# A change to a kernel

A Trainium2 kernel in raw Bass. Each change is traced through the code before it is run; then its result is given, and at the end why.

## The kernel

This version passes the check below. Parts that the changes do not touch are left out, as marked.

~~~python
from contextlib import ExitStack
import concourse.bass as bass
from concourse import mybir
P = 128
ALU = mybir.AluOpType
ACT = mybir.ActivationFunctionType
AX = mybir.AxisListType
F32 = mybir.dt.float32
F32R = mybir.dt.float32r
BF16 = mybir.dt.bfloat16
F16 = mybir.dt.float16
I32 = mybir.dt.int32
RING = 4
AHEAD = 2
# ... lines 15 to 18 left out
EPS = 1e-5
HEADS = 16
FEATURE_MAJOR = 5
FFN_JOBS = [("gate_up", 0), ("gate_up", 1), ("gate_up", 2), ("down", 0), ("down", 1)]
def gnn_ffn(nc, x, weights, bias_cols, bo, edge_cols, edge_rows, type_weights, clips, w_gate_up, w_down, out):
    N, F = x.shape
    NT = N // P
    KT = F // P
    HALF = F // 2
    D = F // HEADS
    EC = edge_cols.shape[2]
    SPAN = P // 2
    IT = w_gate_up.shape[0] // 2
    I = w_down.shape[2]
    SCALE = float(D) ** -0.5
# ... lines 34 to 38 left out
    with ExitStack() as ctx:
        def sb(name, shape, dt, stack=ctx):
            return stack.enter_context(nc.sbuf_tensor(name, shape, dt))
        def sem(name):
            return ctx.enter_context(nc.semaphore(name))
        bank = [ctx.enter_context(nc.psum_tensor(f"bank{b}", [P, 512], F32)) for b in range(8)]
        rows = sb("rows", [P, NT, F], F32)
        raw = [sb(f"raw{r}", [P, F], F32) for r in range(RING)]
        w_hi = [sb(f"w_hi{r}", [P, F], F32R) for r in range(RING)]
        w_lo = [sb(f"w_lo{r}", [P, F], F32R) for r in range(RING)]
        mask = sb("mask", [P, NT, N], F32)
        gate_upT = sb("gate_upT", [P, KT, 2, IT * P], BF16)
        with ExitStack() as early:
            classes = sb("classes", [P, NT, N], I32, early)
        downT = sb("downT", [P, IT, F], BF16)
        ident = sb("ident", [P, P], F32)
        ident_b = sb("ident_b", [P, P], BF16)
        ones = sb("ones", [P, P], F32)
        bias = sb("bias", [P, 6, KT], F32)
# ... lines 58 to 64 stand in the diff
        type_w = sb("type_w", [P, 5, 4], F32)
        clip = sb("clip", [P, 4, 2], F32)
        gate_up_scale = sb("gate_up_scale", [P, IT, 2], F32)
        down_scale = sb("down_scale", [P, KT], F32)
        q_inv = sb("q_inv", [P, 4], F32)
        extremes = sb("extremes", [P, NT, 2, 2], F32)
        top = sb("top", [P, 24], F32)
        act_scale = sb("act_scale", [P, 2, IT], F32)
        with ExitStack() as early:
            key_parts = sb("key_parts", [P, 2, 192], I32, early)
# ... lines 75 to 77 left out
            edge_i = sb("edge_i", [P, 3, EC], I32, early)
            edge_f = sb("edge_f", [P, 3, EC], F32, early)
            code = sb("code", [P, 3, EC], F32, early)
            place = sb("place", [P, EC], I32, early)
# ... lines 82 to 94 left out
        k2_hi = sb("k2_hi", [P, KT, N], F32R)
        k2_lo = sb("k2_lo", [P, KT, N], F32R)
        q2_hi = sb("q2_hi", [P, KT, N], F32R)
        q2_lo = sb("q2_lo", [P, KT, N], F32R)
        with ExitStack() as late:
            normed2 = sb("normed2", [P, NT, F], F32, late)
            ffn_out = sb("ffn_out", [P, NT, F], F32, late)
        xT_hi = sb("xT_hi", [P, KT, N], F32R)
        xT_lo = sb("xT_lo", [P, KT, N], F32R)
        v2_hi = xT_hi[:].rearrange("p a b -> p (a b)").rearrange("p (m f) -> p m f", m=NT)
        v2_lo = xT_lo[:].rearrange("p a b -> p (a b)").rearrange("p (m f) -> p m f", m=NT)
        with ExitStack() as early:
            normed = sb("normed", [P, NT, F], F32, early)
# ... lines 108 to 116 stand in the diff
        x_landed = [sem(f"x_landed{m}") for m in range(NT)]
        consts_landed = sem("consts_landed")
        edges_landed = sem("edges_landed")
# ... lines 120 to 122 left out
        ident_ready = sem("ident_ready")
        edge_consts = sem("edge_consts")
# ... lines 125 to 128 left out
        dead_ready = sem("dead_ready")
        hot_ready = sem("hot_ready")
# ... lines 131 to 141 stand in the diff
        xT_ready = sem("xT_ready")
        hi_split = sem("hi_split")
        lo_split = sem("lo_split")
# ... lines 145 to 152 left out
        v2_hi_ready = sem("v2_hi_ready")
        v2_ready = sem("v2_ready")
        scores_done = sem("scores_done")
        scored = sem("scored")
        exp_ready = sem("exp_ready")
# ... lines 158 to 167 left out
        norm2_ready = sem("norm2_ready")
        norm2_turned = sem("norm2_turned")
# ... lines 170 to 185 left out
        out_first = sem("out_first")
        out_second = sem("out_second")
# ... lines 188 to 193 stand in the diff
            return slice(0, P), slice(4 * c, 4 * c + 4), slice(m * P, (m + 1) * P)
        def chunk(p, g, r, j):
# ... lines 196 to 200 left out
        def _(sp):
            for m in range(NT):
# ... lines 203 to 208 stand in the diff
                    sp.wait_ge(lo_split, g * RING + (r + 1 - RING))
                    sp.dma_start(raw[r][:], weights[bass.ds(g * RING + r, 1)].rearrange("a p f -> (a p) f")) \
                        .then_inc(w_landed[r], 16)
            for m in range(NT):
                for h in range(2):
                    s = slice(h * HALF, (h + 1) * HALF)
                    sp.wait_ge((out_first, out_second)[h], m + 1)
                    sp.dma_start(out.rearrange("(m p) f -> p m f", p=P)[:, m, s], rows[:, m, s]).then_inc(stored, 16)
            sp.wait_ge(stored, 16 * NT * 2)
        @block.gpsimd
        def _(pool):
            steps = [0]
            def step(ins):
# ... lines 222 to 247 stand in the diff
                pool.tensor_tensor(rows[:, m, :], rows[:, m, :], bo_all[:], ALU.add).then_inc(residual_ready, 1)
            def load_ffn(j):
# ... lines 250 to 252 left out
                if kind == "gate_up":
                    for g in range(2):
                        pool.dma_start(ffn_raw[:, g * F:(g + 1) * F], w_gate_up[2 * t + g]).then_inc(ffn_landed, 16)
# ... lines 256 to 260 left out
            def ffn_integers(j):
                width, tiles = (F, 2) if FFN_JOBS[j][0] == "gate_up" else (I, 4)
                pool.wait_ge(ffn_scaled, j + 1)
                for g in range(tiles):
                    s = slice(g * width, (g + 1) * width)
                    step(pool.tensor_scalar(ffn_raw[:, s], ffn_raw[:, s], q_inv[:, g:g + 1], ROUND, ALU.mult, ALU.add))
                if j:
                    pool.wait_ge(ffn_turned, j)
                s = slice(0, tiles * width)
                pool.tensor_scalar(ffn_int[:, s], ffn_raw[:, s], -ROUND, 1.0, ALU.add, ALU.mult) \
                    .then_inc(ffn_rounded, 1)
# ... lines 272 to 285 stand in the diff
                    load_ffn(j + 1)
            for h in range(HEADS):
                for m in range(NT):
                    pool.wait_ge(inv_ready, NT * h + m + 1)
                    pool.tensor_scalar(probs[h % 2][:, m, :], probs[h % 2][:, m, :], row_inv[:, h % 2, m:m + 1], 1.0,
                                       ALU.mult, ALU.mult).then_inc(probs_ready, 1)
            pool.wait_ge(scored, NT * HEADS)
            for t in range(KT):
                pool.tensor_scalar(diagonals[:, t * P:(t + 1) * P], ident[:], down_scale[:, t:t + 1], 1.0,
                                   ALU.mult, ALU.mult).then_inc(diagonals_ready, 1)
            for n in range(2 * NT):
                at = piece(n)
                pool.wait_ge(x_clipped, n + 1)
                pool.tensor_scalar(xqT[at], turned[at], -ROUND, 1.0, ALU.add, ALU.mult).then_inc(xq_ready, 1)
# ... lines 300 to 304 left out
        def _(pe):
            def three(out_ap, a_hi, a_lo, b_hi, b_lo, first, last):
                pe.matmul(out_ap, a_hi, b_hi, start=first, stop=False)
                pe.matmul(out_ap, a_hi, b_lo, start=False, stop=False)
                return pe.matmul(out_ap, a_lo, b_hi, start=False, stop=last)
            pe.sem_inc(unit_done, RING)
            pe.sem_inc(y_ready, RING)
            pe.sem_inc(hot_used, HOT_RING)
            pe.wait_ge(ident_ready, 1)
# ... lines 314 to 324 stand in the diff
                    yield bank[MASK_BANK[m]][:, 0:N], loop_code[:], loops[:, m, :]
            def project(p):
                src_hi, src_lo = (xT_hi, xT_lo) if p % 2 == 0 else (yT_hi, yT_lo)
                if p == 0:
                    pe.wait_ge(xT_ready, 2 * NT)
                with pe.Fori(0, GROUPS) as g:
                    for r in range(RING):
                        u = unit(p, g, r)
                        pe.wait_ge(lo_split, u + 1)
# ... lines 334 to 340 left out
                        mm.then_inc(unit_done, 1)
                        if p in (1, 2):
                            for j in range(HOT_CHUNKS):
# ... lines 344 to 348 left out
                                mm.then_inc(hot_used, 1)
            def turn_ffn(j):
                kind, t = FFN_JOBS[j]
                pe.wait_ge(ffn_rounded, j + 1)
                if kind == "gate_up":
                    for g, b in enumerate((4, 7)):
                        if t == 0 and b == 7:
                            pe.wait_ge(classes_ready, 2)
                        into = bank[b][:].bitcast(BF16)
                        for k in range(KT):
                            mm = pe.transpose(into[:, k * P:(k + 1) * P],
                                              ffn_int[:, g * F + k * P:g * F + (k + 1) * P], ident_b[:])
                else:
                    for it in range(IT):
                        into = bank[4 if it < 2 else 7][:].bitcast(BF16)
                        w = min(P, I - it * P)
                        for q in range(4):
                            c = (4 * (it % 2) + q) * P
# ... lines 367 to 372 stand in the diff
            pe.matmul(bank[4][64:64 + SPAN, 0:EC], overridden[64:64 + EC, :], ident_b[64:64 + EC, 64:64 + EC],
                      start=True, stop=True).then_inc(dead_ready, 1)
            pe.wait_ge(edge_consts, 1)
# ... lines 376 to 379 left out
            for into, codes, places in loops_half():
                mm = pe.matmul(into, codes, places, start=False, stop=True)
            mm.then_inc(mask_summed, 1)
# ... lines 383 to 389 left out
            pe.wait_ge(classes_ready, 2 * NT)
            for h in range(2):
                for r in range(RING):
                    pe.wait_ge(lo_split, unit(5, h, r) + 1)
                    for b in range(2):
# ... lines 395 to 398 left out
                        for m in range(NT):
                            if h == 0 and k == 0:
                                pe.wait_ge(y_ready, 4 * KT + RING + m + 1 + RING)
                            n = slice(m * P, (m + 1) * P)
                            mm = three(bank[V2_BANKS[h][m]][:], yT_hi[:, k, n], yT_lo[:, k, n],
                                       w_hi[r][:, s], w_lo[r][:, s], k == 0, k == KT - 1)
                            if k == KT - 1 and m < NT - 1:
                                mm.then_inc(v2_done, 1)
# ... lines 407 to 422 stand in the diff
                else:
                    pe.wait_ge(v2_ready, 2 * NT)
                    pe.wait_ge(ffn_ready, 10)
                for m in range(NT):
                    pe.wait_ge(probs_ready, NT * h + m + 1)
                    for c in range(NT):
                        mm = pe.transpose(bank[3 + c][:, m * P:(m + 1) * P], probs[h % 2][:, m, c * P:(c + 1) * P],
                                          ident[:])
                mm.then_inc(probs_turned, 1)
            def values(h):
# ... lines 433 to 440 left out
                mm.then_inc(values_done, 1)
            def output_unit(r):
                pe.wait_ge(lo_split, unit(6, 0, r) + 1)
                for b in range(2):
                    k = 2 * r + b
                    pe.wait_ge(o_ready, 2 * k + 2)
                    s = slice(b * HALF, (b + 1) * HALF)
                    for m in range(NT):
                        n = slice(m * P, (m + 1) * P)
                        mm = three(bank[m][:], yT_hi[:, k, n], yT_lo[:, k, n], w_hi[r][:, s], w_lo[r][:, s],
                                   k == 0, k == KT - 1)
# ... lines 452 to 463 stand in the diff
            turn_probs(HEADS - 1)
            output_unit(1)
            values(HEADS - 1)
            output_unit(2)
            output_unit(3)
            pe.wait_ge(o_ready, HEADS)
            pe.wait_ge(diagonals_ready, KT)
            for t in range(KT):
                mm = pe.matmul(bank[6 + t // 4][:, t % 4 * P:(t % 4 + 1) * P], ones[:], diagonals[:, t * P:(t + 1) * P],
                               start=True, stop=True)
            mm.then_inc(spread_done, 1)
            pe.wait_ge(pT_ready, NT * HEADS)
            for m in range(NT):
                n = slice(m * P, (m + 1) * P)
                for k in range(KT):
                    if m == 0 and k % 2 == 0:
                        pe.wait_ge(lo_split, unit(6, 1, k // 2) + 1)
                    s = slice(k % 2 * HALF, (k % 2 + 1) * HALF)
                    mm = three(bank[3 + m][:], yT_hi[:, k, n], yT_lo[:, k, n], w_hi[k // 2][:, s], w_lo[k // 2][:, s],
                               k == 0, k == KT - 1)
                mm.then_inc(wo_done, 1)
            def top_as_row(n):
                pe.wait_ge(top_ready, n + 1)
                pe.transpose(bank[7][0:1, 0:P], top[:, n:n + 1], ident[:]).then_inc(top_row, 1)
            def spread_top(n):
                pe.wait_ge(top_one, n + 1)
# ... lines 490 to 505 stand in the diff
                    for k in range(KT):
                        if g == 0 and t == 0 and k % 4 == 0:
                            pe.wait_ge(xq_ready, 2 * NT if k else NT)
                        mm = pe.matmul(bank[GATE_UP_BANKS[g][t]][:, 0:N], gate_upT[:, k, g, t * P:(t + 1) * P],
                                       xqT[:, k, :], start=(k == 0), stop=(k == KT - 1))
                    mm.then_inc(gate_up_done, 1)
            top_as_row(1)
            spread_top(1)
            for m in range(NT):
                for h in range(2):
# ... lines 516 to 521 left out
                    mm.then_inc(down_done, 1)
        @block.scalar
        def _(act):
            def head(p, g, r):
                n = (r + AHEAD) % RING
                groups = g + (p * GROUPS + (r + AHEAD) // RING)
                act.wait_ge(w_landed[n], groups * 16 + 16)
                act.wait_ge(unit_done, unit(p, g, r) + (AHEAD + 1))
                act.activation(w_hi[n][:], raw[n][:], ACT.Copy).then_inc(hi_split, 1)
# ... lines 531 to 547 stand in the diff
            act.wait_ge(act_step, 1)
            act.activation(type_w[:, 2, :], type_w[:, 1, :], ACT.Exp, scale=-1.0).then_inc(act_step, 1)
            act.wait_ge(act_step, 2)
            act.activation(type_w[:, 3, :], type_w[:, 2, :], ACT.Ln, bias=1.0).then_inc(softplus_exp, 1)
            def project(p):
                dst = (yT_hi, q2_hi, yT_hi, k2_hi, yT_hi)[p]
                with act.Fori(0, GROUPS) as g:
                    for r in range(RING):
                        head(p, g, r)
                        act.wait_ge(unit_done, unit(p, g, r) + (1 + RING))
                        act.activation(dst[:, bass.ds(g * RING + r, 1), :].rearrange("p a n -> p (a n)"),
                                       bank[r][:, 0:N], ACT.Identity,
                                       bias=bias[:, p, bass.ds(g * RING + r, 1)]).then_inc(y_hi_ready, 1)
            def take_ffn(j):
                kind, t = FFN_JOBS[j]
                act.wait_ge(ffn_turned, j + 1)
                into = bank[4][:].bitcast(BF16)
                if kind == "gate_up":
                    ins = act.activation(gate_upT[:, :, 0, t * P:(t + 1) * P], into.rearrange("p (k i) -> p k i", k=KT),
                                         ACT.Copy)
                else:
# ... lines 569 to 574 stand in the diff
            take_ffn(0)
            project(3)
            take_ffn(1)
            project(4)
            take_ffn(2)
            act.wait_ge(mask_ready, 1)
            for h in range(2):
                for r in range(RING):
                    head(5, h, r)
                for m in range(NT):
                    if m < NT - 1:
                        act.wait_ge(v2_done, 2 * h + m + 1)
                    else:
                        act.wait_ge(unit_done, unit(5, h, RING - 1) + 1 + RING)
# ... lines 589 to 602 stand in the diff
                    act.activation(pT_hi[:, c, :], bank[3 + c][:, 0:N], ACT.Copy).then_inc(pT_hi_ready, 1)
            def output_head(h):
                a = slice(h % 2 * D, (h % 2 + 1) * D)
# ... lines 606 to 615 stand in the diff
                if i >= 2:
                    output_head(i - 2)
            for r in range(2, RING + AHEAD):
                head(6, r // RING, r % RING)
# ... lines 620 to 630 stand in the diff
            for t in range(IT):
                act.wait_ge(gate_up_done, t + 1)
                act.activation(gate_s[:, t, :], bank[GATE_UP_BANKS[0][t]][:, 0:N], ACT.Sigmoid,
                               scale=act_scale[:, 0, t:t + 1]).then_inc(gate_sigmoid, 1)
        @block.vector
        def _(dve):
            steps = [0]
            def step(ins):
                ins.then_inc(dve_step, 1)
                steps[0] += 1
                dve.wait_ge(dve_step, steps[0])
            def f32(ap):
                return ap.bitcast(F32)
            def tail(p, g, r):
# ... lines 645 to 675 stand in the diff
                                          op0=ALU.mult, op1=ALU.add))
            dve.sem_inc(compared, 1)
            def project(p):
                dst_lo = (yT_lo, q2_lo, yT_lo, k2_lo, yT_lo)[p]
                dst_hi = (yT_hi, q2_hi, yT_hi, k2_hi, yT_hi)[p]
                with dve.Fori(0, GROUPS) as g:
                    for r in range(RING):
# ... lines 683 to 691 left out
                        dve.scalar_tensor_tensor(out=dst_lo[:, c, :].rearrange("p a n -> p (a n)"), in0=bank[r][:, 0:N],
                                                 scalar=bias[:, p, c], in1=f32(dst_hi[:, c, :].rearrange("p a n -> p (a n)")),
                                                 op0=ALU.add, op1=ALU.subtract).then_inc(y_ready, 1)
            def one_hots(p, g, r, j):
# ... lines 696 to 700 left out
                dve.tensor_scalar(dst_hot[b][:], count[:], edge_f[:, 1, c], None, ALU.is_equal).then_inc(hot_ready, 1)
            def find_doubles(g, r):
                w = SPAN // KT
                at = g * (RING * w) + r * w
                n = g * (2 * RING) + 2 * r
                own = keys[:, bass.ds(at, w)].unsqueeze(2).to_broadcast([P, w, P - 1])
                later = bass.AP(keys, at + 1, [[keys.shape[1], P], [1, w], [1, P - 1]])
                dve.wait_ge(compared, n + 1)
# ... lines 709 to 714 stand in the diff
                if kind == "gate_up":
                    view, scale = ffn_raw[:].rearrange("p (t f) -> p t f", t=2), gate_up_scale[:, t, :]
                else:
                    view = ffn_raw[:, 0:4 * I].rearrange("p (t i) -> p t i", t=4)
                    scale = down_scale[:, 4 * t:4 * t + 4]
                n = view.shape[1]
                step(dve.tensor_reduce(scale, view, AX.X, ALU.max, apply_absolute_value=True))
                step(dve.tensor_scalar(scale, scale, 1e-30, 1.0 / QMAX, ALU.max, ALU.mult))
                dve.reciprocal(q_inv[:, 0:n], scale).then_inc(ffn_scaled, 1)
            def take_ffn(j):
                kind, t = FFN_JOBS[j]
                dve.wait_ge(ffn_turned, j + 1)
                into = bank[7][:].bitcast(BF16)
                if kind == "gate_up":
                    ins = dve.tensor_copy(gate_upT[:, :, 1, t * P:(t + 1) * P], into.rearrange("p (k i) -> p k i", k=KT))
                else:
# ... lines 731 to 751 stand in the diff
            ffn_scales(0)
            project(2)
            dve.wait_ge(mask_summed, 1)
            for m in range(NT):
                sums = bank[MASK_BANK[m]][:, 0:N]
                dve.tensor_scalar(classes[:, m, :], sums.bitcast(I32), 3 << 23, 64 << 23, ALU.bitwise_and,
                                  ALU.bitwise_or).then_inc(classes_ready, 1)
                dve.tensor_scalar(mask[:, m, :], sums, 0.0, NO_EDGE, ALU.is_equal, ALU.mult).then_inc(classes_ready, 1)
# ... lines 760 to 771 stand in the diff
            project(4)
# ... lines 773 to 791 stand in the diff
                    dve.wait_ge(scores_done, NT * h + m + 1)
                    if h >= 2:
                        dve.wait_ge(probs_turned, h - 1)
                    dve.tensor_tensor_reduce(out=probs[b][:, m, :], in0=bank[m][:, 0:N], in1=mask[:, m, :],
                                             scale=-SCALE, scalar=3.0e38, op0=ALU.add, op1=ALU.min,
                                             accum_out=neg_max[:, b, m:m + 1]).then_inc(scored, 1)
            def inverse_sums(h, tiles):
                b = h % 2
# ... lines 800 to 805 stand in the diff
                    dve.tensor_tensor(pT_lo[:, c, :], bank[3 + c][:, 0:N], f32(pT_hi[:, c, :]), ALU.subtract) \
                        .then_inc(pT_ready, 1)
            def output_tail(h):
                a = slice(h % 2 * D, (h % 2 + 1) * D)
                dve.wait_ge(o_hi_ready, h + 1)
# ... lines 811 to 829 stand in the diff
                    if h == 0 and m == NT - 1:
                        dve.wait_ge(unit_done, unit(6, 0, RING - 1) + 1 + RING)
# ... lines 832 to 834 left out
                    step(dve.tensor_tensor_reduce(out=rows[:, m, s], in0=bank[3 * h + m][:], in1=rows[:, m, s], scale=1.0,
                                                  scalar=-3.0e38, op0=ALU.add, op1=ALU.max,
                                                  accum_out=extremes[:, m, h, 0:1]))
# ... lines 838 to 853 stand in the diff
            def scale_from_top(n):
                dve.wait_ge(top_all, n + 1)
                step(dve.tensor_scalar(top[:, 4 + n:5 + n], bank[6][:, n:n + 1], clip[:, 3, n:n + 1], 1.0 / QMAX,
                                       ALU.mult, ALU.mult))
                dve.reciprocal(top[:, 6 + n:7 + n], top[:, 4 + n:5 + n]).then_inc(quant_ready, 1)
# ... lines 859 to 869 stand in the diff
            step(ins)
            for n in range(2 * NT):
# ... lines 872 to 905 left out
def kernel(x, src, dst, edge_type_5, L0_gnn_edge_type_weights, L0_gnn_wq, L0_gnn_bq, L0_gnn_wk, L0_gnn_bk, L0_gnn_wv,
# ... lines 907 to 911 left out
    N, F = x.shape
    KT = F // P
    EC = src.shape[0] // P
# ... lines 915 to 920 left out
        tiles = -(-w.shape[0] // P)
# ... lines 922 to 947 left out
~~~

## The check

Each version is built for the chip and then run in the instruction-level simulator with its race detector on. The run must end, and the outputs must be finite and agree with the reference within bounds. A version can fail by a data race, a semaphore race, a deadlock, NaN or inf, wrong values, a read of memory that it has not written, or a refusal by the build. The simulator fills memory that was never written with NaN and refuses most reads of bytes that still belong to an earlier tile.

## Change 1, to the kernel above

~~~diff
--- before.py
+++ after.py
@@ -58,7 +58,7 @@
         bo_all = sb("bo_all", [P, F], F32)
         stats = sb("stats", [P, NT, 2, 6], F32)
         mean_var = sb("mean_var", [P, NT, 2], F32)
-        newton = sb("newton", [P, 5, NT], F32)
+        newton = sb("newton", [P, 6, NT], F32)
         neg_max = sb("neg_max", [P, 2, NT], F32)
         row_sum = sb("row_sum", [P, 2, NT], F32)
         row_inv = sb("row_inv", [P, 2, NT], F32)
@@ -108,9 +108,9 @@
         yT_hi = sb("yT_hi", [P, KT, N], F32R)
         yT_lo = sb("yT_lo", [P, KT, N], F32R)
         with ExitStack() as early:
+            picked = [sb(f"picked{b}", [P, NT, N], F32, early) for b in range(2)]
             ffn_raw = sb("ffn_raw", [P, 2 * F], F32, early)
             ffn_int = sb("ffn_int", [P, 2 * F], BF16, early)
-            picked = sb("picked", [P, NT, N], F32, early)
         probs = [sb(f"probs{b}", [P, NT, N], F32) for b in range(2)]
         pT_hi = sb("pT_hi", [P, NT, N], F32R)
         pT_lo = sb("pT_lo", [P, NT, N], F32R)
@@ -131,11 +131,15 @@
         hot_used = sem("hot_used")
         mask_summed = sem("mask_summed")
         classes_ready = sem("classes_ready")
+        picked_ready = sem("picked_ready")
+        picked_used = sem("picked_used")
+        keys_cleared = sem("keys_cleared")
+        codes_ready = sem("codes_ready")
         softplus_exp = sem("softplus_exp")
-        type_w_ready = sem("type_w_ready")
         mask_ready = sem("mask_ready")
         var_ready = sem("var_ready")
         root_ready = sem("root_ready")
+        std_ready = sem("std_ready")
         norm_ready = sem("norm_ready")
         norm_turned = sem("norm_turned")
         xT_hi_ready = sem("xT_hi_ready")
@@ -188,6 +192,7 @@
         stored = sem("stored")
         MASK_BANK = (7, 5, 6)
         GATE_UP_BANKS = ((0, 1, 2), (3, 4, 5))
+        TURN_ORDER = (0, 1, 3, 4, 2, 5)
         V2_BANKS = ((0, 1, 2), (5, 6, 3))
         def piece(n):
             c, m = n // NT, n % NT
@@ -203,6 +208,11 @@
                 sp.dma_start(rows[:, m, :], x.rearrange("(m p) f -> p m f", p=P)[:, m, :]).then_inc(x_landed[m], 16)
             for r in range(RING):
                 sp.dma_start(raw[r][:], weights[r]).then_inc(w_landed[r], 16)
+            sp.dma_start(edge_i[:], edge_cols.rearrange("a p c -> p a c")).then_inc(edges_landed, 16)
+            sp.wait_ge(keys_cleared, 1)
+            for a in range(2):
+                sp.dma_start(key_parts[0:EC, a, 0:P], edge_rows[a]).then_inc(edges_landed, 16)
+                sp.dma_start(key_parts[64:64 + EC, a, 0:SPAN], edge_rows[a][:, SPAN:P]).then_inc(edges_landed, 16)
             with sp.Fori(1, UNITS // RING) as g:
                 for r in range(RING):
                     sp.wait_ge(hi_split, g * RING + (r + 1 - RING))
@@ -222,26 +232,38 @@
                 ins.then_inc(pool_step, 1)
                 steps[0] += 1
                 pool.wait_ge(pool_step, steps[0])
-            pool.dma_start(type_w[:, 0, :], type_weights.partition_broadcast(P)).then_inc(consts_landed, 16)
-            pool.dma_start(clip[:, 0, :], clips.partition_broadcast(P)).then_inc(consts_landed, 16)
-            pool.dma_start(bias[:], bias_cols).then_inc(consts_landed, 16)
             step(pool.memset(ones[:], 1.0))
             step(pool.affine_select(out=ident[:], in_=ones[:], compare_op=ALU.is_equal, fill=0.0, base=0,
                                     pattern=[[-1, P]], channel_multiplier=1))
             pool.tensor_copy(ident_b[:], ident[:]).then_inc(ident_ready, 1)
-            pool.wait_ge(ident_ready, 1)
-            step(pool.memset(key_parts[:], -1))
-            pool.dma_start(edge_i[:], edge_cols.rearrange("a p c -> p a c")).then_inc(edges_landed, 16)
-            for a in range(2):
-                pool.dma_start(key_parts[0:EC, a, 0:P], edge_rows[a]).then_inc(edges_landed, 16)
-                pool.dma_start(key_parts[64:64 + EC, a, 0:SPAN], edge_rows[a][:, SPAN:P]).then_inc(edges_landed, 16)
+            pool.memset(key_parts[:], -1).then_inc(keys_cleared, 1)
+            pool.dma_start(type_w[:, 0, :], type_weights.partition_broadcast(P)).then_inc(consts_landed, 16)
+            pool.dma_start(clip[:, 0, :], clips.partition_broadcast(P)).then_inc(consts_landed, 16)
+            pool.dma_start(bias[:], bias_cols).then_inc(consts_landed, 16)
+            for u in range(AHEAD):
+                pool.wait_ge(hi_split, u + 1)
+                pool.tensor_tensor(w_lo[u][:], raw[u][:], w_hi[u][:].bitcast(F32), ALU.subtract).then_inc(lo_split, 1)
             pool.dma_start(bo_all[:], bo.partition_broadcast(P)).then_inc(bo_landed, 16)
             step(pool.iota(count[:], [[1, N]], base=0, channel_multiplier=0, allow_small_or_imprecise_dtypes=True))
             step(pool.iota(place[:], [[4, EC]], base=32, channel_multiplier=0))
+            step(pool.tensor_scalar(place[:], place[:], 2.0 ** 23, 1.0, ALU.mult, ALU.mult))
+            pool.wait_ge(ident_ready, 1)
             step(pool.memset(loops[:], 0.0))
             for m in range(NT):
                 step(pool.tensor_copy(loops[:, m, m * P:(m + 1) * P], ident_b[:]))
             pool.tensor_scalar(loop_code[:], ident_b[:], 2.0 ** -97, 1.0, ALU.mult, ALU.mult).then_inc(edge_consts, 1)
+            pool.wait_ge(edges_landed, 16 * 5)
+            step(pool.tensor_copy(edge_f[:], edge_i[:]))
+            kinds = edge_f[:, 2, :]
+            for v, c in ((1.0, 1.0), (2.0, 2.0), (3.0, 4.0)):
+                to = code[:, 0, :] if v == 1.0 else code[:, 1, :]
+                step(pool.tensor_scalar(to, kinds, v, c, ALU.is_equal, ALU.mult))
+                if v != 1.0:
+                    step(pool.tensor_tensor(code[:, 0, :], code[:, 0, :], to, ALU.add))
+            for v, o in ((4.0, ALU.is_ge), (0.0, ALU.is_equal)):
+                step(pool.tensor_scalar(code[:, 1, :], kinds, v, 8.0, o, ALU.mult))
+                step(pool.tensor_tensor(code[:, 0, :], code[:, 0, :], code[:, 1, :], ALU.add))
+            pool.tensor_tensor(code[:, 0, :], code[:, 0, :], place[:].bitcast(F32), ALU.mult).then_inc(codes_ready, 1)
             pool.wait_ge(norm_ready, NT)
             pool.wait_ge(bo_landed, 16)
             for m in range(NT):
@@ -272,14 +294,13 @@
             load_ffn(0)
             ffn_integers(0)
             load_ffn(1)
-            pool.wait_ge(classes_ready, 2 * NT)
-            pool.wait_ge(type_w_ready, 1)
             for j in range(4):
-                step(pool.tensor_scalar(picked[:], classes[:].bitcast(F32), 2.0 ** (j - 63), type_w[:, 4, j:j + 1], ALU.is_equal, ALU.mult))
-                last = pool.tensor_tensor(mask[:], mask[:], picked[:], ALU.add)
-                if j < 3:
-                    step(last)
-            last.then_inc(mask_ready, 1)
+                pool.wait_ge(picked_ready, j + 1)
+                if j:
+                    pool.wait_ge(picked_used, j)
+                pool.tensor_tensor(mask[:], mask[:], picked[j % 2][:], ALU.add).then_inc(picked_used, 1)
+            pool.wait_ge(picked_used, 4)
+            pool.sem_inc(mask_ready, 1)
             for j in range(1, len(FFN_JOBS)):
                 ffn_integers(j)
                 if j < len(FFN_JOBS) - 1:
@@ -314,11 +335,9 @@
             for n in range(2 * NT):
                 m, c = n // 2, n % 2
                 pe.wait_ge(norm_ready, m + 1)
-                if n >= 4:
-                    pe.wait_ge(xT_ready, n - 3)
                 for j in range(4):
                     k = 4 * c + j
-                    mm = pe.transpose(bank[n % 4][:, j * P:(j + 1) * P], normed[:, m, k * P:(k + 1) * P], ident[:])
+                    mm = pe.transpose(bank[2 + n][:, j * P:(j + 1) * P], normed[:, m, k * P:(k + 1) * P], ident[:])
                 mm.then_inc(norm_turned, 1)
             def loops_half():
                 for m in range(NT):
@@ -367,6 +386,16 @@
                             mm = pe.transpose(into[0:w, c:c + P], ffn_int[:, q * I + it * P:q * I + it * P + w],
                                               ident_b[:])
                 mm.then_inc(ffn_turned, 1)
+            def scores(h):
+                a, c = slice(h % 2 * D, (h % 2 + 1) * D), h // 2
+                for m in range(NT):
+                    if h:
+                        pe.wait_ge(scored, NT * (h - 1) + m + 1)
+                    else:
+                        pe.wait_ge(v2_ready, m + 1)
+                    n = slice(m * P, (m + 1) * P)
+                    three(bank[m][:, 0:N], q2_hi[a, c, n], q2_lo[a, c, n], k2_hi[a, c, :], k2_lo[a, c, :],
+                          True, True).then_inc(scores_done, 1)
             project(0)
             pe.wait_ge(compared, 2 * KT + 1)
             pe.matmul(bank[4][0:SPAN, 0:EC], overridden[0:EC, :], ident_b[0:EC, 0:EC], start=True, stop=True)
@@ -407,16 +436,8 @@
                     mm.then_inc(unit_done, 1)
                 pe.wait_ge(ffn_ready, 6 + 2 * h)
                 turn_ffn(3 + h)
-            def scores(h):
-                a, c = slice(h % 2 * D, (h % 2 + 1) * D), h // 2
-                for m in range(NT):
-                    if h:
-                        pe.wait_ge(scored, NT * (h - 1) + m + 1)
-                    else:
-                        pe.wait_ge(v2_ready, m + 1)
-                    n = slice(m * P, (m + 1) * P)
-                    three(bank[m][:, 0:N], q2_hi[a, c, n], q2_lo[a, c, n], k2_hi[a, c, :], k2_lo[a, c, :],
-                          True, True).then_inc(scores_done, 1)
+                if h == 0:
+                    scores(0)
             def turn_probs(h):
                 if h:
                     pe.wait_ge(pT_ready, NT * h)
@@ -452,12 +473,11 @@
                         if k == KT - 1 and m < NT - 1:
                             mm.then_inc(wo_done, 1)
                 mm.then_inc(unit_done, 1)
-            for i in range(HEADS):
+            for i in range(1, HEADS):
                 scores(i)
                 if i >= 2:
                     values(i - 2)
-                if i >= 1:
-                    turn_probs(i - 1)
+                turn_probs(i - 1)
             values(HEADS - 2)
             pe.wait_ge(scored, NT * HEADS)
             output_unit(0)
@@ -490,16 +510,16 @@
                 pe.matmul(bank[6][:, n:n + 1], ones[0:1, :], top[0:1, 2 + n:3 + n], start=True, stop=True) \
                     .then_inc(top_all, 1)
             pe.wait_ge(spread_ready, 2)
-            top_as_row(0)
-            for n in range(2 * NT):
+            for n in TURN_ORDER:
                 c, m = n // NT, n % NT
-                if c == 0:
-                    pe.wait_ge(norm2_ready, m + 1)
+                if n == 2:
+                    top_as_row(0)
+                pe.wait_ge(norm2_ready, m + 1)
                 for j in range(4):
                     k = 4 * c + j
                     mm = pe.transpose(bank[n][:, j * P:(j + 1) * P], normed2[:, m, k * P:(k + 1) * P], ident[:])
                 mm.then_inc(norm2_turned, 1)
-                if n == 0:
+                if n == 2:
                     spread_top(0)
             for g in range(2):
                 for t in range(IT):
@@ -531,17 +551,26 @@
             def head_of_first(u):
                 act.wait_ge(w_landed[u], 16)
                 act.activation(w_hi[u][:], raw[u][:], ACT.Copy).then_inc(hi_split, 1)
-            def root(n):
-                act.wait_ge(var_ready, n + 1)
-                act.activation(newton[:, 1, :], newton[:, 2, :], ACT.Sqrt).then_inc(root_ready, 1)
+            def root(n, m):
+                act.wait_ge(var_ready, NT * n + m + 1)
+                act.activation(newton[:, 1, m:m + 1], newton[:, 2, m:m + 1], ACT.Sqrt).then_inc(root_ready, 1)
+            def normalise(m):
+                act.wait_ge(std_ready, m + 1)
+                act.activation(normed[:, m, :], rows[:, m, :], ACT.Identity, bias=newton[:, 5, m:m + 1],
+                               scale=newton[:, 0, m:m + 1]).then_inc(norm_ready, 1)
+            root(0, 0)
+            normalise(0)
+            root(0, 1)
             head_of_first(0)
-            root(0)
+            root(0, 2)
+            normalise(1)
+            normalise(2)
             head_of_first(1)
             for n in range(2 * NT):
                 m, c = n // 2, n % 2
                 act.wait_ge(norm_turned, n + 1)
                 act.activation(xT_hi[:, 4 * c:4 * c + 4, m * P:(m + 1) * P],
-                               bank[n % 4][:].rearrange("p (k n) -> p k n", k=4), ACT.Copy).then_inc(xT_hi_ready, 1)
+                               bank[2 + n][:].rearrange("p (k n) -> p k n", k=4), ACT.Copy).then_inc(xT_hi_ready, 1)
             act.wait_ge(consts_landed, 48)
             act.activation(clip[:, 1, :], clip[:, 0, :], ACT.Exp, scale=-1.0).then_inc(softplus_exp, 1)
             act.activation(type_w[:, 1, :], type_w[:, 0, :], ACT.Abs).then_inc(act_step, 1)
@@ -569,6 +598,12 @@
                     ins = act.activation(downT[:, 0:2, 4 * t * P:4 * (t + 1) * P],
                                          into.rearrange("p (t f) -> p t f", t=2), ACT.Copy)
                 ins.then_inc(ffn_ready, 1)
+            def exponentials(h, tiles):
+                b = h % 2
+                for m in tiles:
+                    act.wait_ge(scored, NT * h + m + 1)
+                    act.activation(probs[b][:, m, :], probs[b][:, m, :], ACT.Exp, bias=neg_max[:, b, m:m + 1],
+                                   scale=-1.0, accum_out=row_sum[:, b, m:m + 1]).then_inc(exp_ready, 1)
             project(0)
             project(1)
             project(2)
@@ -589,14 +624,8 @@
                     act.activation(v2_hi[:, m, h * HALF:(h + 1) * HALF], bank[V2_BANKS[h][m]][:], ACT.Copy) \
                         .then_inc(v2_hi_ready, 1)
                 take_ffn(3 + h)
-            head(6, 0, 0)
-            head(6, 0, 1)
-            def exponentials(h, tiles):
-                b = h % 2
-                for m in tiles:
-                    act.wait_ge(scored, NT * h + m + 1)
-                    act.activation(probs[b][:, m, :], probs[b][:, m, :], ACT.Exp, bias=neg_max[:, b, m:m + 1],
-                                   scale=-1.0, accum_out=row_sum[:, b, m:m + 1]).then_inc(exp_ready, 1)
+                if h == 0:
+                    exponentials(0, range(NT))
             def probs_head(h):
                 act.wait_ge(probs_turned, h + 1)
                 for c in range(NT):
@@ -606,10 +635,12 @@
                 act.wait_ge(values_done, h + 1)
                 act.activation(yT_hi[a, h // 2, :], bank[6 + h % 2][a, 0:N], ACT.Identity,
                                bias=bias[a, 5, h // 2:h // 2 + 1]).then_inc(o_hi_ready, 1)
-            for i in range(HEADS + 2):
+            for i in range(1, HEADS + 2):
                 if i < HEADS:
                     exponentials(i, range(NT - 1))
-                if 1 <= i <= HEADS:
+                if i <= AHEAD:
+                    head(6, 0, i - 1)
+                if i <= HEADS:
                     probs_head(i - 1)
                 if i < HEADS:
                     exponentials(i, (NT - 1,))
@@ -620,11 +651,12 @@
             act.wait_ge(spread_done, 1)
             for b in range(2):
                 act.activation(spread[:, b * HALF:(b + 1) * HALF], bank[6 + b][:], ACT.Copy).then_inc(spread_ready, 1)
-            root(1)
+            for m in range(NT):
+                root(1, m)
             act.activation(clip[:, 1, :], clip[:, 0, :], ACT.Sigmoid).then_inc(softplus_exp, 1)
             act.wait_ge(quant_ready, 1)
             for n in range(2 * NT):
-                act.wait_ge(norm2_turned, n + 1)
+                act.wait_ge(norm2_turned, TURN_ORDER.index(n) + 1)
                 act.activation(turned[piece(n)],
                                bank[n][:].rearrange("p (k n) -> p k n", k=4), ACT.Identity, bias=top[:, 8:9],
                                scale=top[:, 6:7]).then_inc(x_rounded, 1)
@@ -645,31 +677,33 @@
                 n = (r + AHEAD) % RING
                 dve.wait_ge(hi_split, unit(p, g, r) + (AHEAD + 1))
                 dve.tensor_tensor(w_lo[n][:], raw[n][:], f32(w_hi[n][:]), ALU.subtract).then_inc(lo_split, 1)
-            def inverse_std(n):
-                y, root, v, t, u = (newton[:, i, :] for i in range(5))
-                dve.tensor_scalar(v, mean_var[:, :, 1], EPS, None, ALU.add).then_inc(var_ready, 1)
-                dve.wait_ge(root_ready, n + 1)
+            def variance(n, m):
+                step(dve.bn_aggr(mean_var[:, m, :], stats[:, m, :, :]))
+                dve.tensor_scalar(newton[:, 2, m:m + 1], mean_var[:, m, 1:2], EPS, None, ALU.add).then_inc(var_ready, 1)
+            def inverse_std(n, m):
+                y, root, v, t, u = (newton[:, i, m:m + 1] for i in range(5))
+                dve.wait_ge(root_ready, NT * n + m + 1)
                 step(dve.reciprocal(y, root))
                 step(dve.scalar_tensor_tensor(out=t, in0=y, scalar=-0.5, in1=y, op0=ALU.mult, op1=ALU.mult))
                 step(dve.tensor_tensor(u, t, v, ALU.mult))
                 step(dve.scalar_tensor_tensor(out=y, in0=u, scalar=1.5, in1=y, op0=ALU.add, op1=ALU.mult))
-            for m in range(NT):
-                dve.wait_ge(x_landed[m], 16)
-                for h in range(2):
-                    step(dve.bn_stats(stats[:, m, h, :], rows[:, m, h * HALF:(h + 1) * HALF]))
-                step(dve.bn_aggr(mean_var[:, m, :], stats[:, m, :, :]))
-            inverse_std(0)
-            for m in range(NT):
-                dve.tensor_scalar(normed[:, m, :], rows[:, m, :], mean_var[:, m, 0:1], newton[:, 0, m:m + 1],
-                                  ALU.subtract, ALU.mult).then_inc(norm_ready, 1)
-            for u in range(AHEAD):
-                dve.wait_ge(hi_split, u + 1)
-                dve.tensor_tensor(w_lo[u][:], raw[u][:], f32(w_hi[u][:]), ALU.subtract).then_inc(lo_split, 1)
+            def shift(m):
+                dve.scalar_tensor_tensor(out=newton[:, 5, m:m + 1], in0=mean_var[:, m, 0:1], scalar=-1.0,
+                                         in1=newton[:, 0, m:m + 1], op0=ALU.mult, op1=ALU.mult).then_inc(std_ready, 1)
+            for m in range(NT + 1):
+                if m < NT:
+                    dve.wait_ge(x_landed[m], 16)
+                    dve.bn_stats(stats[:, m, 0, :], rows[:, m, 0:HALF])
+                    step(dve.bn_stats(stats[:, m, 1, :], rows[:, m, HALF:F]))
+                    variance(0, m)
+                if m:
+                    inverse_std(0, m - 1)
+                    shift(m - 1)
             for n in range(2 * NT):
                 m, c = n // 2, n % 2
                 dve.wait_ge(xT_hi_ready, n + 1)
                 at = (slice(0, P), slice(4 * c, 4 * c + 4), slice(m * P, (m + 1) * P))
-                dve.tensor_tensor(xT_lo[at], bank[n % 4][:].rearrange("p (k n) -> p k n", k=4), f32(xT_hi[at]),
+                dve.tensor_tensor(xT_lo[at], bank[2 + n][:].rearrange("p (k n) -> p k n", k=4), f32(xT_hi[at]),
                                   ALU.subtract).then_inc(xT_ready, 1)
             dve.wait_ge(edges_landed, 16 * 5)
             step(dve.scalar_tensor_tensor(out=keys[:], in0=key_parts[:, 0, :], scalar=float(N), in1=key_parts[:, 1, :],
@@ -709,6 +743,11 @@
                 dve.tensor_tensor(same[:], own, later, ALU.is_equal).then_inc(compared, 1)
                 dve.wait_ge(compared, n + 2)
                 dve.tensor_reduce(overridden[:, bass.ds(at, w)], same[:], AX.X, ALU.max).then_inc(compared, 1)
+            def pick(j):
+                if j >= 2:
+                    dve.wait_ge(picked_used, j - 1)
+                dve.tensor_scalar(picked[j % 2][:], classes[:].bitcast(F32), 2.0 ** (j - 63), type_w[:, 4, j:j + 1],
+                                  ALU.is_equal, ALU.mult).then_inc(picked_ready, 1)
             def ffn_scales(j):
                 kind, t = FFN_JOBS[j]
                 dve.wait_ge(ffn_landed, 32 * (j + 1))
@@ -731,21 +770,10 @@
                     w = I - 2 * P
                     ins = dve.tensor_copy(downT[0:w, 2, 4 * t * P:4 * (t + 1) * P], into[0:w, 0:4 * P])
                 ins.then_inc(ffn_ready, 1)
-            step(dve.tensor_copy(edge_f[:], edge_i[:]))
-            kinds = edge_f[:, 2, :]
-            for v, c in ((1.0, 1.0), (2.0, 2.0), (3.0, 4.0)):
-                to = code[:, 0, :] if v == 1.0 else code[:, 1, :]
-                step(dve.tensor_scalar(to, kinds, v, c, ALU.is_equal, ALU.mult))
-                if v != 1.0:
-                    step(dve.tensor_tensor(code[:, 0, :], code[:, 0, :], to, ALU.add))
-            for v, o in ((4.0, ALU.is_ge), (0.0, ALU.is_equal)):
-                step(dve.tensor_scalar(code[:, 1, :], kinds, v, 8.0, o, ALU.mult))
-                step(dve.tensor_tensor(code[:, 0, :], code[:, 0, :], code[:, 1, :], ALU.add))
-            dve.wait_ge(edge_consts, 1)
-            step(dve.tensor_scalar(place[:], place[:], 23, None, ALU.logical_shift_left))
-            step(dve.tensor_tensor(code[:, 0, :], code[:, 0, :], place[:].bitcast(F32), ALU.mult))
+            dve.wait_ge(lo_split, AHEAD)
             project(0)
             dve.wait_ge(dead_ready, 1)
+            dve.wait_ge(codes_ready, 1)
             step(dve.tensor_scalar(code[:, 1, :], bank[4][:, 0:EC], -1.0, 1.0, ALU.mult, ALU.add))
             step(dve.tensor_tensor(code[:, 2, :], code[:, 0, :], code[:, 1, :], ALU.mult))
             project(1)
@@ -760,12 +788,16 @@
             dve.wait_ge(softplus_exp, 2)
             step(dve.tensor_scalar(type_w[:, 4, :], type_w[:, 0, :], 0.0, None, ALU.max))
             step(dve.tensor_tensor(type_w[:, 4, :], type_w[:, 4, :], type_w[:, 3, :], ALU.add))
-            dve.tensor_scalar(type_w[:, 4, :], type_w[:, 4, :], 1.0 / SCALE, None, ALU.mult).then_inc(type_w_ready, 1)
+            step(dve.tensor_scalar(type_w[:, 4, :], type_w[:, 4, :], 1.0 / SCALE, None, ALU.mult))
+            pick(0)
+            pick(1)
             step(dve.tensor_scalar(clip[:, 2, :], clip[:, 1, :], 1.0, None, ALU.add))
             step(dve.reciprocal(clip[:, 3, :], clip[:, 2, :]))
             step(dve.memset(top[:, 8:9], ROUND))
             take_ffn(0)
             ffn_scales(1)
+            pick(2)
+            pick(3)
             project(3)
             take_ffn(1)
             ffn_scales(2)
@@ -773,19 +805,6 @@
             take_ffn(2)
             ffn_scales(3)
             dve.wait_ge(mask_ready, 1)
-            for h in range(2):
-                for r in range(RING):
-                    tail(5, h, r)
-                for m in range(NT):
-                    s = slice(h * HALF, (h + 1) * HALF)
-                    dve.wait_ge(v2_hi_ready, NT * h + m + 1)
-                    dve.tensor_tensor(v2_lo[:, m, s], bank[V2_BANKS[h][m]][:], f32(v2_hi[:, m, s]), ALU.subtract) \
-                        .then_inc(v2_ready, 1)
-                take_ffn(3 + h)
-                if h == 0:
-                    ffn_scales(4)
-            tail(6, 0, 0)
-            tail(6, 0, 1)
             def masked_max(h):
                 b = h % 2
                 for m in range(NT):
@@ -800,6 +819,19 @@
                 for m in tiles:
                     dve.wait_ge(exp_ready, NT * h + m + 1)
                     dve.reciprocal(row_inv[:, b, m:m + 1], row_sum[:, b, m:m + 1]).then_inc(inv_ready, 1)
+            for h in range(2):
+                for r in range(RING):
+                    tail(5, h, r)
+                for m in range(NT):
+                    s = slice(h * HALF, (h + 1) * HALF)
+                    dve.wait_ge(v2_hi_ready, NT * h + m + 1)
+                    dve.tensor_tensor(v2_lo[:, m, s], bank[V2_BANKS[h][m]][:], f32(v2_hi[:, m, s]), ALU.subtract) \
+                        .then_inc(v2_ready, 1)
+                take_ffn(3 + h)
+                if h == 0:
+                    ffn_scales(4)
+                    masked_max(0)
+                    inverse_sums(0, range(NT))
             def probs_tail(h):
                 for c in range(NT):
                     dve.wait_ge(pT_hi_ready, NT * h + c + 1)
@@ -811,19 +843,24 @@
                 dve.scalar_tensor_tensor(out=yT_lo[a, h // 2, :], in0=bank[6 + h % 2][a, 0:N],
                                          scalar=bias[a, 5, h // 2:h // 2 + 1], in1=f32(yT_hi[a, h // 2, :]),
                                          op0=ALU.add, op1=ALU.subtract).then_inc(o_ready, 1)
-            for i in range(HEADS + 3):
+            for i in range(1, HEADS + 3):
                 if i < HEADS:
                     masked_max(i)
+                if i <= AHEAD:
+                    tail(6, 0, i - 1)
                 if i >= 3:
                     output_tail(i - 3)
                 if i < HEADS:
                     inverse_sums(i, range(NT - 1))
-                if 1 <= i <= HEADS:
+                if i <= HEADS:
                     probs_tail(i - 1)
                 if i < HEADS:
                     inverse_sums(i, (NT - 1,))
             for r in range(2, RING + AHEAD):
                 tail(6, r // RING, r % RING)
+            def normalise(m):
+                dve.tensor_scalar(normed2[:, m, :], rows[:, m, :], mean_var[:, m, 0:1], newton[:, 0, m:m + 1],
+                                  ALU.subtract, ALU.mult).then_inc(norm2_ready, 1)
             for h in range(2):
                 for m in range(NT):
                     s = slice(h * HALF, (h + 1) * HALF)
@@ -838,16 +875,15 @@
                     dve.tensor_reduce(extremes[:, m, h, 1:2], rows[:, m, s], AX.X, ALU.min)
                     step(dve.bn_stats(stats[:, m, h, :], rows[:, m, s]))
                     if h == 1:
-                        step(dve.bn_aggr(mean_var[:, m, :], stats[:, m, :, :]))
-            inverse_std(1)
-            ends = extremes[:].rearrange("p m h e -> p m (h e)")
-            step(dve.tensor_tensor(ends, ends, mean_var[:, :, 0:1].to_broadcast([P, NT, 4]), ALU.subtract))
-            step(dve.tensor_tensor(ends, ends, newton[:, 0, :].unsqueeze(2).to_broadcast([P, NT, 4]), ALU.mult))
+                        variance(1, m)
+                        inverse_std(1, m)
+                        ends = extremes[:, m, :, :].rearrange("p h e -> p (h e)")
+                        step(dve.tensor_scalar(ends, ends, mean_var[:, m, 0:1], newton[:, 0, m:m + 1], ALU.subtract,
+                                               ALU.mult))
+                        if m < NT - 1:
+                            normalise(m)
             dve.tensor_reduce(top[:, 0:1], extremes[:].rearrange("p m h e -> p (m h e)"), AX.X, ALU.max,
                               apply_absolute_value=True).then_inc(top_ready, 1)
-            def normalise(m):
-                dve.tensor_scalar(normed2[:, m, :], rows[:, m, :], mean_var[:, m, 0:1], newton[:, 0, m:m + 1],
-                                  ALU.subtract, ALU.mult).then_inc(norm2_ready, 1)
             def top_of_row(n):
                 dve.wait_ge(top_row, n + 1)
                 dve.tensor_reduce(top[0:1, 2 + n:3 + n], bank[7][0:1, 0:P], AX.X, ALU.max).then_inc(top_one, 1)
@@ -859,11 +895,9 @@
                 dve.wait_ge(quant_ready, n + 1)
             def clip_rounded(ap):
                 return dve.tensor_scalar(ap, ap, ROUND + QMAX, ROUND - QMAX - 1.0, ALU.min, ALU.max)
-            normalise(0)
+            normalise(NT - 1)
             top_of_row(0)
-            normalise(1)
             scale_from_top(0)
-            normalise(2)
             for g in range(2):
                 ins = dve.tensor_scalar(act_scale[:, g, :], gate_up_scale[:, :, g], top[:, 4:5], 1.0,
                                         ALU.mult, ALU.mult)
~~~

### Trace

1. Hunks, in order.
- `newton` gains a sixth row. `picked` becomes two buffers placed before `ffn_raw`.
- New semaphores are `picked_ready`, `picked_used`, `keys_cleared`, `codes_ready` and `std_ready`; `type_w_ready` goes. `TURN_ORDER` is new.
- SP takes the edge DMAs. Pool takes the first two `w_lo` subtractions and the edge codes, and adds `picked[j % 2]` into `mask`.
- PE turns into banks 2 to 7, runs `scores(0)` inside the V pass, and uses `TURN_ORDER` for the second norm.
- ACT runs roots per tile, normalises the first norm, and moves `exponentials(0)` and two heads.
- DVE computes variance per tile, runs `pick`, moves `masked_max(0)` and the tails, and scales `extremes` and normalises per tile.

2. Placement. The shapes imply N=384, F=1024, NT=3, KT=8. The end region was max(8192+4096+4608, 4*4608) = 18432 bytes. Now the early part is 9216+8192+4096 = 21504, so growth is 3072 plus 12 for `newton`. The visible large tensors are: `rows` 12288, `raw`/`w_hi`/`w_lo` 49152, `mask` 4608, `gate_upT` 12288, `downT` 6144, identities and `ones` with `bias` 1472, `bo_all` 4096, k2/q2 49152, xT 24576, yT 24576, end 21504. They total 209856, against about 208 KiB. The visible small tensors add less than 1 KiB. `key_parts` and its neighbours are early and overlaid by `k2_hi`. Lines 75 to 94 are partly left out, so the total stays open by about 2 KiB; nothing printed exceeds the limit.

3. Aliases there. `picked[0]` and `picked[1]` lie under `probs[0]` and `probs[1]`; `ffn_raw` and `ffn_int` lie under `pT_hi` and `pT_lo`. Does the early `masked_max(0)` destroy live FFN data? It writes `probs[0]`, bytes 0 to 4608, while `ffn_raw` starts at 9216. The last read of `picked` precedes `mask_ready`, on which DVE waits. `pT_hi` is first written in `probs_head(0)` after `probs_turned`, and `turn_probs(0)` has `pe.wait_ge(ffn_ready, 10)`. The regions are therefore free when rewritten.

4. First norm. DVE m=0: two `bn_stats`, `bn_aggr`, `var_ready` 1. m=1: `var_ready` 2, then `inverse_std(0, 0)` needs `root_ready` 1, and `shift(0)` gives `std_ready` 1. ACT: `root(0,0)`, `normalise(0)` at `std_ready` 1, `root(0,1)` at `var_ready` 2, head, `root(0,2)` at 3, then the other normalises. Trip m=3 performs only the inverse for tile 2. No cycle appears. The first `bn_stats` has no wait, but the stepped second one finishes after it: the Trainium skill, "VectorE: DVE Perf Modes", says a next op starts once the pipe empties, and the step adds the required semaphore wait. `newton[:, 5, m]` is written by `shift` before `std_ready`.
 The formula x*inv - mean*inv is the same value. Pool's write to `rows` waits for `norm_ready` 3, by then behind both readers.

5. Turns. n=0..5 go to banks 2..7, one each, so dropping the `xT_ready` wait reuses no bank. ACT reads, then `xT_hi_ready` lets DVE read. `project(0)` writes banks 0 to 3 only after `xT_ready` 6.

6. `lo_split` now has two incrementing engines. Can a wait be met by either? Pool gives 1 and 2. DVE's next increments are tails in `project(0)`, behind `dve.wait_ge(lo_split, AHEAD)`. SP's reload of `raw[0]` waits for `lo_split` 1, which is Pool's own read finishing. The order is fixed.

7. Edges. `key_parts` memset increments `keys_cleared`, and SP waits before its four DMAs; with `edge_i` the count is 80. SP moving these from gpsimd matters if a cast were needed; `edge_i` and `key_parts` are I32, and the source dtype stands in left-out lines. `place` becomes (32+4c)*2^23: a small integer times a power of two, exact in fp32 and below 2^31 while 32+4c < 256, so the bits equal the old shift. Pool operands are all SBUF. Every code step is waited for, and `ident_b` is read after `ident_ready`.
 DVE reads `code` after `codes_ready`. `count` used to be covered by `edge_consts`; it is stepped on Pool before `codes_ready`. Printed PE uses of hots are p 1 and 2, both later; lines 683 to 691 are left out.

8. `pick`. 0 and 1 run after the stepped `type_w[:, 4]`. `pick(2)` waits for `picked_used` 1, `pick(3)` for 2. Pool trip 0 waits `picked_ready` 1; trip 1 waits 2 and used 1; trip 3 waits 4 and 3. Pool reaches trip 0 after `load_ffn(1)`, with `ffn_scaled` 1 produced before `project(2)`. `mask_ready` is a sequencer increment, which is no completion signal alone, but `pool.wait_ge(picked_used, 4)` stands before it. `classes` shares bytes with `downT`, first written by `take_ffn(3)`, after `mask_ready`.

9. V pass, h=0. PE `turn_ffn(3)`, then `scores(0)` writes bank m after `v2_ready` m+1, when DVE has read that bank. h=1 uses 5, 6, 3, and FFN uses 4 and 7. DVE: `take_ffn(3)`, `ffn_scales(4)` (Pool loads job 4 after `ffn_integers(3)`, whose inputs are ready), `masked_max(0)`, then reciprocals fed by ACT's `exponentials(0)`. PE h=1 units 0 and 1 have weights from `tail(5,0,2)` and `tail(5,0,3)`; units 2 and 3 wait for tails behind `inverse_sums(0)`, which needs no h=1 work. Is that circular? No.

10. Attention loop from i=1. `masked_max(1)` needs `scores(1)`; ACT does `exponentials(1)` tiles 0 and 1, `head(6,0,0)`, `probs_head(0)`; DVE does `tail(6,0,0)` before the reciprocals. i=2 matches with r=1. At i=15, `scores(15)` and `turn_probs(14)` keep the old order; i=16 and later handle only draining, as before.

11. Second norm. ACT reaches `root(1, 0)` after `spread_done`, which PE issues before its h=1 output, so DVE's wait for `root_ready` 4 can be met by `var_ready` 4. Tiles 1 and 2 give 5 and 6. `ends` is read after the stepped `bn_stats`, with both scalars F32. `normed2` lies on `v2_hi`, whose last reader `values(15)` precedes `wo_done`.

12. `TURN_ORDER`: PE does 0, 1, 3, 4 on `norm2_ready` 1, 2, 1, 2. Bank 3 was read by DVE before `normalise(0)`, bank 4 before `normalise(1)`, bank 5 before the third. At n=2 `top_as_row(0)` waits for `top_ready`, raised before `normalise(2)`; `spread_top(0)` follows. ACT waits 1, 2, 5, 3, 4, 6, exactly the positions. `xq_ready` 3 then frees banks 0 to 2 for gate_up.

13. Weighing: no fault is met. The riskiest new access is `masked_max(0)` writing `probs[0]` during FFN work, closed by `dve.wait_ge(mask_ready, 1)` and the new placement of `ffn_raw`. Remaining doubt is the space in left-out lines and the edge dtypes. The forecast is that the version should pass.

Verdict before the run: it passes the check (chance of passing: 85 in 100).

### Result

The version passed the check.

## Why change 1 passed

A near version failed with a semaphore race:

~~~text
SemaphoreRace: DVE (I-3236) increments semaphore 136:lo_split from 2 to 3 and is not ordered after SP (I-4956)'s wait for it >= 1, which can be met by Pool (I-139) (incremented it to 1) and also by this update: on hardware the wait may pass after either.
~~~

From that version to this one:

~~~diff
--- before.py
+++ after.py
@@ -771,4 +771,5 @@
                     ins = dve.tensor_copy(downT[0:w, 2, 4 * t * P:4 * (t + 1) * P], into[0:w, 0:4 * P])
                 ins.then_inc(ffn_ready, 1)
+            dve.wait_ge(lo_split, AHEAD)
             project(0)
             dve.wait_ge(dead_ready, 1)
~~~

The easiest place to break is `lo_split`, which has two producers. Pool raises it to 1 and 2 after its subtractions for `u` 0 and 1, and DVE's tails raise it from there.

DVE's first tail in `project(0)` waits only for `hi_split` at 3. ACT supplies that increment without waiting for Pool's `w_lo` work. Without a gate, DVE's increment could therefore come first and meet SP's wait for 1. SP would then reload `raw[0]` while Pool may still need it, and PE's wait for the first unit could pass before `w_lo[0]` is written. These consequences are not run.

The near version lacks exactly `dve.wait_ge(lo_split, AHEAD)`. Its message names DVE raising 2 to 3, SP's wait for `>= 1`, and Pool's increment to 1. Pool had already reached 2 in that run, but nothing forced it.

With the line, only Pool can supply the first two counts, since every DVE increment stands behind it. SP's wait for 1 is then met by Pool's own finished read.

The deciding rule, stated by the message, is that a wait must not be one that different, unordered increments can meet. The code shows which increments those are.

On a chip. No chip run of this version is shown, and a pass in the simulator leaves that open.

The trace in hindsight. The forecast was right. Step 6 decided it: it named both incrementing engines and closed the question with `dve.wait_ge(lo_split, AHEAD)`, the line the near version lacks.

Step 4 is false in "a next op starts once the pipe empties": the Vector engine page adds that a next op that is not held starts earlier. It is also false in "performs only the inverse for tile 2": trip 3 also runs `shift(2)`.

The recounted sums hold: 209856 bytes, and ACT's waits 1, 2, 5, 3, 4, 6. Steps 2 and 7 left space and edge dtypes to unprinted lines; the pass settles both for the build and this check.

To carry over. When the first of a counted semaphore's increments move to another engine and a consumer waits for only those low counts, check that the remaining producer's first increment is ordered after the moved increments or after the consumers' waits for them, because a consumer's low threshold may otherwise be met by the wrong one.
